# A change to a kernel

A Trainium2 kernel in raw Bass. Each change is traced through the code before it is run; then its result is given, and at the end why.

## The inputs

From the reference program:

~~~python
kernel_name = 'mk_gnn_resnorm_d1_gnn_r8_658456'
_drawn_inputs = setup_inputs
def setup_inputs(seed: int=0):
    np.random.seed(seed)
    _w = jnp.asarray
    def _rec_inputs():
        import jax
        import jax.numpy as jnp
        _gk = jax.random.key(seed)
        x = -0.0005121 + 1.001 * jax.random.normal(jax.random.fold_in(_gk, 1), (12500, 64), jnp.float32)
        src = jax.random.randint(jax.random.fold_in(_gk, 2), (400000,), 0, 12500, jnp.int32)
        dst = jnp.minimum((12500 * jax.random.uniform(jax.random.fold_in(_gk, 3), (400000,)) ** 2.0).astype(jnp.int32), 99999)
        _o = jnp.argsort(dst, stable=True)
        src = src[_o]
        dst = dst[_o]
        edge_attr_64 = -9.77346e-05 + 0.999888 * jax.random.normal(jax.random.fold_in(_gk, 12), (400000, 64), jnp.float32)
        return (x, src, dst, edge_attr_64)
    x, src, dst, edge_attr_64 = _rec_inputs()
    def _L0_gnn_setup():
        import jax, jax.numpy as jnp
        import numpy as np
        N_NODES = 6250
        N_EDGES = 100000
        NDIM_IN = 64
        EDIM = 64
        NDIM_OUT = 64
        key = jax.random.key(seed)
        ks = jax.random.split(key, 8)
        def xav(k, shape):
            fan_in, fan_out = (shape[0], shape[-1])
            std = np.sqrt(2.0) * np.sqrt(2.0 / (fan_in + fan_out))
            return jax.random.normal(k, shape, dtype=jnp.float32) * std
        return {'nfeats': jax.random.normal(ks[0], (N_NODES, NDIM_IN), dtype=jnp.float32), 'efeats': jax.random.normal(ks[1], (N_EDGES, EDIM), dtype=jnp.float32), 'W_ne': xav(ks[2], (NDIM_IN + EDIM, NDIM_OUT)), 'W_attn': xav(ks[3], (2 * NDIM_IN + EDIM, 1)), 'b_attn': jnp.zeros((1,), dtype=jnp.float32), 'W_out': xav(ks[4], (NDIM_IN + NDIM_OUT, NDIM_OUT)), 'src': jax.random.randint(ks[5], (N_EDGES,), 0, N_NODES, dtype=jnp.int64 if jax.config.jax_enable_x64 else jnp.int32), 'dst': jax.random.randint(ks[6], (N_EDGES,), 0, N_NODES, dtype=jnp.int64 if jax.config.jax_enable_x64 else jnp.int32)}
    _L0_gnn_all = _L0_gnn_setup()
    _L0_gnn_in = {k: v for k, v in _L0_gnn_all.items() if k in ('W_ne', 'W_attn', 'b_attn', 'W_out')}
    del _L0_gnn_all
    return {'x': x, 'src': src, 'dst': dst, 'edge_attr_64': edge_attr_64, 'L0_gnn_W_ne': _L0_gnn_in['W_ne'], 'L0_gnn_W_attn': _L0_gnn_in['W_attn'], 'L0_gnn_b_attn': _L0_gnn_in['b_attn'], 'L0_gnn_W_out': _L0_gnn_in['W_out']}
def setup_inputs(seed=0):
    import zlib
    import numpy as np
    out = dict(_drawn_inputs(seed))
    spreads = {}
    factors = {}
    for name, (base, spread) in spreads.items():
        noise = np.random.default_rng([zlib.crc32(name.encode()), seed]).standard_normal(out[name].shape)
        drawn = base * np.exp(spread * noise) if base else spread * noise
        out[name] = jnp.asarray(drawn.astype(out[name].dtype))
    for name, factor in factors.items():
        out[name] = (out[name] * factor).astype(out[name].dtype)
    return out
~~~

## The kernel

This version passes the check below. Parts that the changes do not touch are left out, as marked.

~~~python
from contextlib import ExitStack
import concourse.bass as bass
from concourse import mybir
F32 = mybir.dt.float32
I32 = mybir.dt.int32
U32 = mybir.dt.uint32
ALU = mybir.AluOpType
ACT = mybir.ActivationFunctionType
AX = mybir.AxisListType.X
AXY = mybir.AxisListType.XY
P = 128
J = 8
ST = P * J
RING = 10
# ... lines 15 to 17 left out
F = 64
# ... lines 19 to 25 left out
EPS = 1e-5
FAR = 2.0 ** 48
UNSEEN = 1e24
KEEP = 1e30
# ... lines 30 to 35 stand in the diff
    NL = N - (NB - 1) * P
    NT = -(-E // ST)
    JL = (E - (NT - 1) * ST) // P
    TURNS = (NT - 1) // RING
    PAIRS = NB // 2
    YT = YS = 7
# ... lines 42 to 49 stand in the diff
    chunks = [(b, min(CB, NB - b)) for b in range(0, NB, CB)]
    ctx = ExitStack()
    with ctx:
        def sb(name, shape, dt=F32):
            return ctx.enter_context(nc.sbuf_tensor(name, shape, dt))
        def ps(name, shape, dt=F32):
            return ctx.enter_context(nc.psum_tensor(name, shape, dt))
        def sem(name):
            return ctx.enter_context(nc.semaphore(name))
        bounds_i = nc.dram_tensor("bounds_i", (TC * P, 2), I32, kind="Internal").ap()
        bounds_f = nc.dram_tensor("bounds_f", (TC * P, 2), F32, kind="Internal").ap()
        scores = nc.dram_tensor("scores", (2, ST), F32, kind="Internal").ap()
        ident = sb("ident", [P, P])
        pcol_i = sb("pcol_i", [P, 1], I32)
        pcol = sb("pcol", [P, 1])
        wcol_i = sb("wcol_i", [P, NB + 1], I32)
# ... lines 66 to 75 left out
        xt = sb("xt", [P, NB, F])
        y1 = sb("y1", [P, NB + 2, F])
        y0 = y1[:, 2:NB + 2, :]
# ... lines 79 to 81 left out
        V = sb("V", [P, LEADIN + RING * SLOT + (J - 1) * XW + 2 * (EF_AT - J + 1) - SLOT])
        Vs = V[:, LEADIN:LEADIN + RING * SLOT].rearrange("p (s w) -> p s w", w=SLOT)
        Vx = Vs[:, :, 0:J * XW].rearrange("p s (j w) -> p s j w", w=XW)
        Ve = Vs[:, :, EF_AT:EF_AT + J * F].rearrange("p s (j f) -> p s j f", f=F)
        srcs = sb("srcs", [P, RING, J], U32)
# ... lines 87 to 93 stand in the diff
        keep = sb("keep", [P, NT, 2])
        low = sb("low", [P, TC, 2])
        low_i = sb("low_i", [P, TC, 4], I32)
        bi = sb("bi", [P, TC, 2], I32)
        bf = sb("bf", [P, TC, 2])
        prod = sb("prod", [P, J * 2 * F])
        u = sb("u", [P, 2, J])
# ... lines 101 to 114 left out
        zs = sb("zs", [P, P])
        zTs = sb("zTs", [P, P])
        fl = sb("fl", [P, BACK])
        fm = sb("fm", [P, BACK])
        fv = sb("fv", [P, BACK])
        fs = sb("fs", [P, BACK])
        rs = sb("rs", [P, BACK])
        ro = sb("ro", [P, GROUP, F])
        fy = prod[:, 0:BACK * F]
        fr = prod[:, BACK * F:2 * BACK * F]
        fout = sb("fout", [P, GROUP, F])
        nidlast = sb("nidlast", [P, 1])
# ... lines 127 to 134 stand in the diff
        dst_t = raw[:, 0:TC * ST].rearrange("p (c e) -> p c e", c=TC)
        psE = ps("psE", [P, ST])
        psS = ps("psS", [P, ST])
# ... lines 138 to 143 left out
        z_out = psM[:, P:P + F]
# ... lines 145 to 156 left out
        trip_in = sem("trip_in")
# ... lines 158 to 195 left out
        table = sem("table")
# ... lines 197 to 201 left out
        fin_rl = sem("fin_rl")
        fin_y = sem("fin_y")
        fin_r = sem("fin_r")
# ... lines 205 to 211 stand in the diff
        scaled = sem("scaled")
        rows_out = [sem(f"rows_out{q}") for q in range(GROUP)]
        late_out = sem("late_out")
# ... lines 215 to 217 left out
        back_var = sem("back_var")
        back_std = sem("back_std")
# ... lines 220 to 223 left out
        def edge_rows(dram, t):
            return dram[bass.ds(t * ST, ST)] if not isinstance(t, int) else dram[t * ST:(t + 1) * ST]
        @block.sync
        def _(sp):
            full = NT - 1
            def load_src(t, s):
                sp.dma_start(srcs[:, s, :], edge_rows(src, t).rearrange("(p j) -> p j", j=J).bitcast(U32)).then_inc(idx_in[s], 16)
            def load_ef(t, s):
                sp.dma_start(Ve[:, s, :, :], (ef[bass.ds(t * ST, ST), :]).rearrange("(p j) f -> p j f", j=J)).then_inc(ef_in[s], 16)
            def load_dst(t, r):
                sp.dma_start(dbc[:, r, :], edge_rows(dst, t).rearrange("(a e) -> a e", a=1).broadcast_to((P, ST))).then_inc(d_in[r], 16)
            def store_scores(n, r):
                sp.wait_ge(u_done, n + 1)
                sp.dma_start(scores[r, :].rearrange("(p j) -> p j", j=J), u[:, r, :]).then_inc(u_out, 16)
            def spread_scores(n, r):
                sp.wait_ge(u_out, 16 * n + 16)
                sp.dma_start(ubc[:, r, :], scores[r:r + 1, :].broadcast_to((P, ST))).then_inc(u_in[r], 16)
            for s in range(2):
                load_src(s, s)
            sp.dma_start(wa[:, :], w_att.rearrange("a b -> b a").broadcast_to((P, 3 * F))).then_inc(w_in, 16)
            sp.dma_start(ba[:, :], b_att.rearrange("(a b) -> a b", a=1).broadcast_to((P, 1))).then_inc(w_in, 16)
# ... lines 245 to 255 left out
            sp.wait_ge(bounds_ready, 2)
            sp.dma_start(bounds_i.rearrange("(c p) k -> p c k", p=P), bi[:, :, :]).then_inc(bounds_out, 16)
            sp.dma_start(bounds_f.rearrange("(c p) k -> p c k", p=P), bf[:, :, :]).then_inc(bounds_out, 16)
# ... lines 259 to 265 stand in the diff
                spread_scores(n, n)
            for s in range(6, RING):
                load_ef(s, s)
# ... lines 269 to 272 left out
            def step(k, s):
                t, n, r = RING * k + s, RING * k + (s - RING + LEAD), (s + LEAD) % 2
                store_scores(n, r)
                load_dst(n, r)
                spread_scores(n, r)
                if not isinstance(k, int) or s + AHEAD < RING:
                    ahead = (s + AHEAD) % RING
                    sp.wait_ge(h_in[ahead], 16 * J * (k + (1 if s + AHEAD >= RING else 0)))
                    load_src(t + AHEAD, ahead)
                sp.wait_ge(v_free[s], freed(s, k))
                load_ef(t, s)
            for s in range(AHEAD):
                sp.wait_ge(h_in[s], 16 * J)
# ... lines 286 to 293 stand in the diff
                sp.wait_ge(rows_out[q - 1], 16 * (m + 3) if q else 16 * (m + 2))
                sp.wait_ge(scaled, m + 2)
                sp.dma_start(out[bass.ds(at * P, P), :], ro[:, q, :]).then_inc(rows_out[q], 16)
            with sp.Fori(1, YT + 2) as k:
                for s in range(RING):
                    step(k, s)
            sp.wait_ge(table, 1)
            with sp.Fori(YT + 2, TURNS - 1) as k:
# ... lines 302 to 325 stand in the diff
            sp.wait_ge(u_done, full + 1)
            sp.dma_start(scores[full % 2, 0:JL * P].rearrange("(p j) -> p j", j=JL), u[:, full % 2, 0:JL]).then_inc(u_out, 16)
            sp.wait_ge(dnone_set, 1)
            sp.dma_start(dbc[:, full % 2, 0:JL * P], dst[full * ST:E].rearrange("(a e) -> a e", a=1).broadcast_to((P, JL * P))).then_inc(d_in[full % 2], 16)
# ... lines 330 to 339 stand in the diff
            sp.wait_ge(out_done, 32)
        @block.gpsimd
        def _(pool):
# ... lines 343 to 351 left out
            def gather(s, n):
                for j in range(n):
                    nc.gpsimd.indirect_dma_start(Vx[:, s, j, 1:XW], None, x[:, :],
                                                 bass.IndirectOffsetOnAxis(ap=srcs[:, s, j:j + 1], axis=0)).then_inc(h_in[s], 16)
            for s in range(RING):
                pool.wait_ge(idx_in[s], 16)
                gather(s, J)
            if TURNS > 1:
                arrived = pool.alloc_register("arrived")
                behind = pool.alloc_register("behind")
                with pool.Fori(1, TURNS) as k:
                    pool.reg_mov(arrived, 16 * k + 16)
                    indices = pool.snap(arrived)
                    pool.reg_mov(behind, k + 1)
                    passed = pool.snap(behind)
                    for s in range(RING):
# ... lines 368 to 370 left out
                        gather(s, J)
            pool.wait_ge(idx_in[0], 16 * TURNS + 16)
            pool.wait_ge(v_free[0], TURNS)
            gather(0, JL)
        @block.scalar
        def _(act):
            full = NT - 1
            for c in range(TC):
# ... lines 379 to 381 left out
            pl = full - (TC - 1) * P
            act.dma_start(dst_t[pl:pl + 1, TC - 1, :], dst[E - ST:E].rearrange("(p e) -> p e", e=ST)).then_inc(dt_in, 16)
            for c, (b, n) in enumerate(chunks):
# ... lines 385 to 388 left out
                if m:
                    act.dma_start(xt[:, b:b + m, 0:F], x[b * P:(b + m) * P, :].rearrange("(b p) f -> p b f", p=P)).then_inc(x_in[c], 16)
                if last:
                    act.dma_start(xt[0:NL, NB - 1, 0:F], x[(NB - 1) * P:N, :]).then_inc(xr_in, 16)
# ... lines 393 to 402 left out
            def y_pair(n):
                act.wait_ge(y_ready, n + 2)
                nc.scalar.copy(xsT[:, :], xT_y)
                nc.scalar.copy(y1[:, bass.ds(2 * n, 2), :].rearrange("p b f -> p (b f)"), y_out).then_inc(y_copied, 1)
            def x_pair(n):
                nc.scalar.copy(xs[:, :], xt[:, bass.ds(2 * n, 2), :].rearrange("p b f -> p (b f)")).then_inc(xs_ready, 1)
            act.sem_inc(y_copied, 1)
            g = act.alloc_register("g_act")
            coming = [act.alloc_register(f"coming_count_act{i}") for i in range(RING)]
            act.reg_mov(g, 1)
# ... lines 413 to 415 left out
            def supertile(k, s, ahead):
                t = RING * k + s
                windows = act.snap(coming[s], min_val=1, max_val=NB)
# ... lines 419 to 422 left out
                with act.Fori(0, windows) as w:
                    act.wait_ge(lowf_in, 16)
                    if ahead:
                        nc.scalar.activation(nbias[:, :], nidbias[:, bass.ds(t, 1)], ACT.Identity, bias=wshift[:, bass.ds(w, 1)]).then_inc(nbias_done, 1)
                    else:
                        here = act.snap(at_block, min_val=0, max_val=NB - 1)
                        nc.scalar.activation(nbias[:, :], nidlast[:, :], ACT.Identity, bias=wshift[:, bass.ds(here, 1)]).then_inc(nbias_done, 1)
                    act.wait_ge(nbias_done, g)
                    nc.scalar.activation(psS[:, :], dbc[:, s % 2, :], ACT.Square, bias=nbias[:, 0:1], scale=FAR).then_inc(sq_done, 1)
                    weights_out(0)
                    weights_out(1)
                    if not ahead:
                        act.wait_ge(z_turned, late)
                        nc.scalar.copy(zTs[:, :], zT_ps).then_inc(z_copied, 1)
                        act.wait_ge(scaled, late_rows)
                        rows = act.snap(of_block, min_val=0, max_val=NB - 3)
                        act.dma_start(out[bass.ds(rows * P, P), :], ro[:, GROUP - 1, :]).then_inc(late_out, 16)
                        act.reg_add(late_rows, late_rows, 1)
                        act.reg_add(sent, sent, 16)
                    act.wait_ge(nn_done, g)
                    nc.scalar.activation(ebias[:, :], wnode[:, :], ACT.Identity, bias=nn[:, 0:1], scale=-1.0).then_inc(ebias_done, 1)
                    act.wait_ge(ebias_done, g)
                    nc.scalar.activation(psE[:, :], um[:, :], ACT.Exp, bias=ebias[:, 1:2], scale=SLOPE)
                    nc.scalar.activation(zb[:, :], um[:, :], ACT.Exp, bias=ebias[:, 0:1]).then_inc(e_done, 1)
                    act.wait_ge(rescaled, g)
                    nc.scalar.activation(alpha[:, :], half[:, bass.ds(t, 1), :].rearrange("p a k -> p (a k)"), ACT.Exp, scale=ebias[:, 2:3]).then_inc(alpha_done, 1)
                    if not ahead:
# ... lines 450 to 462 stand in the diff
                for s in range(RING):
                    if s < YS:
                        x_pair(YS * k + s)
# ... lines 466 to 471 stand in the diff
                    supertile(k, s, True)
# ... lines 473 to 491 stand in the diff
            act.wait_ge(scaled, late_rows)
            rows = act.snap(of_block, min_val=0, max_val=NB - 3)
            act.dma_start(out[bass.ds(rows * P, P), :], ro[:, GROUP - 1, :]).then_inc(late_out, 16)
            act.reg_add(sent, sent, 16)
            act.wait_ge(back_turned, 1)
            nc.scalar.copy(pT[:, 0, :], psT[:, 0, :])
# ... lines 498 to 504 stand in the diff
            def step(ins):
                steps[0] += 1
                ins.then_inc(dve_step, 1)
                dve.wait_ge(dve_step, steps[0])
            nc.vector.memset(wo_xx[:, :], 0.0).then_inc(wo_cleared, 1)
            nc.vector.memset(xt[:, NB - 1, :], 0.0).then_inc(xpad, 1)
# ... lines 511 to 518 left out
            nc.vector.memset(slopes[:, 2:3], 0.0)
            nc.vector.memset(low[:, :, :], 0.0)
            nc.vector.memset(xsT[:, :], 0.0)
# ... lines 522 to 528 stand in the diff
                step(nc.vector.tensor_tensor(prod[:, 0:n * F].rearrange("p (b f) -> p b f", f=F), xt[:, b:b + n, 0:F],
                                             wa[:, w * F:(w + 1) * F].unsqueeze(1).broadcast_to((P, n, F)), ALU.mult))
                return nc.vector.tensor_reduce(dest, prod[:, 0:n * F].rearrange("p (b f) -> p b f", f=F), AX, ALU.add)
            loads = sum(1 for c in range(TC) if min(P, NT - 1 - c * P) > 0) + 1
            dve.wait_ge(dt_in, 16 * loads)
            for c in range(TC):
                n = min(P, NT - c * P)
                step(nc.vector.tensor_reduce(low[0:n, c, 0:1], dst_t[0:n, c, :], AX, ALU.min))
                step(nc.vector.tensor_reduce(low[0:n, c, 1:2], dst_t[0:n, c, :], AX, ALU.max))
# ... lines 538 to 544 left out
            nc.vector.tensor_scalar(bi[:, :, 1:2], low_i[:, :, 3:4], 1.0, None, ALU.add).then_inc(bounds_ready, 1)
            nc.vector.tensor_copy(bf[:, :, 1:2], low_i[:, :, 2:3])
            nc.vector.tensor_scalar(bf[:, :, 0:1], low_i[:, :, 1:2], float(P), None, ALU.mult).then_inc(bounds_ready, 1)
# ... lines 548 to 554 left out
            step(nc.vector.tensor_scalar(node[:, 0:NB, 0], node[:, 0:NB, 0], ba[:, 0:1], -1.0, ALU.add, ALU.mult))
            step(nc.vector.tensor_scalar(node[:, 0:NB, 1], node[:, 0:NB, 0], SLOPE, None, ALU.mult))
            def edge_product(s):
                for k, rows in enumerate((Vx[:, s, :, 1:XW], Ve[:, s, :, :])):
                    last = nc.vector.tensor_tensor(prod[:, k * J * F:(k + 1) * J * F].rearrange("p (j f) -> p j f", f=F), rows,
                                                   wa_v[:, k:k + 1, :].broadcast_to((P, J, F)), ALU.mult)
                return last
            def edge_score(i):
                return nc.vector.tensor_reduce(u[:, i, :], prod[:, :].rearrange("p (k j f) -> p j k f", k=2, f=F), AXY, ALU.add)
            dve.wait_ge(wa_copied, 1)
            for s in range(2):
                dve.wait_ge(ef_in[s], 16)
                dve.wait_ge(h_in[s], 16 * J)
# ... lines 568 to 570 left out
            nc.vector.memset(acc[:, 0:TC * ST], 0.0).then_inc(acc_cleared, 1)
# ... lines 572 to 574 left out
            step(nc.vector.tensor_scalar(wshift[:, :], wshift[:, :], -P * FAR, None, ALU.mult))
            dve.wait_ge(lowf_in, 16)
            step(nc.vector.tensor_scalar(half[:, :, 1], lowf[:, :, 1], pcol[:, 0:1], None, ALU.is_gt))
            step(nc.vector.tensor_scalar(half[:, :, 0], half[:, :, 1], -1.0, 1.0, ALU.mult, ALU.add))
            step(nc.vector.scalar_tensor_tensor(nidbias[:, :], half[:, :, 1], float(P), lowf[:, :, 0], ALU.mult, ALU.add))
            step(nc.vector.tensor_scalar(nidbias[:, :], nidbias[:, :], pcol[:, 0:1], -FAR, ALU.add, ALU.mult))
            step(nc.vector.tensor_scalar(nidlast[:, :], half[:, NT - 1:NT, 1], float(P), pcol[:, 0:1], ALU.mult, ALU.add))
            step(nc.vector.tensor_scalar(nidlast[:, :], nidlast[:, :], -FAR, None, ALU.mult))
            step(nc.vector.tensor_scalar(keep[:, :, :], half[:, :, :], -KEEP, KEEP, ALU.mult, ALU.add))
# ... lines 584 to 588 left out
            dve.sem_inc(turned, 1)
            dve.sem_inc(e_done, 1)
            dve.sem_inc(alpha_done, 1)
# ... lines 592 to 605 stand in the diff
            scored = dve.alloc_register("scored")
            produced = dve.alloc_register("produced")
            coming_block = [dve.alloc_register(f"coming_block{i}") for i in range(RING)]
            coming_count = [dve.alloc_register(f"coming_count{i}") for i in range(RING)]
            dve.reg_mov(g, 1)
            for i in range(LAG + 1):
                dve.reg_mov(tile_of[i], 0)
                dve.reg_mov(block_of[i], 0)
            shares = psS[:, 0:2 * AW].rearrange("p (k w) -> p k w", k=2)
            def offsets():
                return (dve.snap(block_of[0], min_val=0, max_val=NB - 1), dve.snap(tile_of[2], min_val=0, max_val=NT - 1),
# ... lines 617 to 620 left out
            def share_out(tb):
                dve.wait_ge(turned, g)
                nc.vector.tensor_tensor(shares, psG[:, 0:AW].unsqueeze(1).broadcast_to((P, 2, AW)),
                                        half[:, bass.ds(tb, 1), :].rearrange("p a k -> p (a k)").unsqueeze(2).broadcast_to((P, 2, AW)), ALU.mult).then_inc(merged, 1)
            def merge(bb):
                dve.wait_ge(merged, g)
                nc.vector.tensor_tensor(accv[:, bass.ds(bb, 2), :], accv[:, bass.ds(bb, 2), :], shares, ALU.add).then_inc(added, 1)
            def rescale(bb):
                dve.wait_ge(added, g)
                nc.vector.tensor_tensor(accv[:, bass.ds(bb, 2), :], accv[:, bass.ds(bb, 2), :], alpha[:, :].unsqueeze(2).broadcast_to((P, 2, AW)), ALU.mult).then_inc(rescaled, 1)
            def pass_on():
                for i in range(LAG, 0, -1):
                    dve.reg_mov(tile_of[i], tile_of[i - 1])
                    dve.reg_mov(block_of[i], block_of[i - 1])
                dve.reg_add(block_of[0], block_of[0], 1)
                dve.reg_add(g, g, 1)
            fe = dve.alloc_register("finishing")
            fp = dve.alloc_register("preparing")
            finish = [dve.alloc_register(f"finish{q}") for q in range(GROUP + 2)]
# ... lines 640 to 650 stand in the diff
                nc.vector.reciprocal(fl[:, 0:1], fl[:, 0:1]).then_inc(fin_rl, 1)
                dve.wait_ge(fin_rl, fp)
                nc.vector.tensor_scalar(zs[:, :], accv[:, b, 1:1 + 2 * F].rearrange("p b f -> p (b f)"), fl[:, 0:1], None, ALU.mult).then_inc(zs_ready, 1)
                dve.reg_add(fp, fp, 1)
# ... lines 655 to 674 stand in the diff
                dve.wait_ge(z_turned, fp)
                finish_block(dve.snap(finish[q], min_val=0, max_val=NB - 3), q, fe)
# ... lines 677 to 706 stand in the diff
                dve.sem_inc(table, 1)
            def supertile(k, s, left, y_steps=None, finishing=False):
                t = RING * k + s
                s2, k2 = (s + 2) % RING, k + (s + 2) // RING
                r = s % 2
                dve.reg_mov(block_of[0], coming_block[s])
                dve.reg_mov(tile_of[0], t)
                dve.reg_mov(scored, 16 * (RING // 2 * k + s // 2) + 16)
                with dve.Fori(0, coming_count[s]):
                    b, tb, bb, bb1 = offsets()
                    ts = bass.ds(t, 1)
                    if left == 0:
                        prepare(dve.snap(of_block, min_val=0, max_val=LAST - 1))
# ... lines 720 to 722 left out
                    nc.vector.tensor_tensor(picked[:, :, :], node[:, bass.ds(b, 2), :],
                                            half[:, ts, :].rearrange("p a k -> p (a k)").unsqueeze(2).broadcast_to((P, 2, 3)), ALU.mult).then_inc(wn0, 1)
                    dve.wait_ge(wn0, g)
                    nc.vector.tensor_tensor(wnode[:, :], picked[:, 0, :], picked[:, 1, :], ALU.add)
# ... lines 727 to 729 left out
                    nc.vector.tensor_tensor_reduce(out=um[:, :], in0=ubc[:, r, :], in1=psS[:, :], scale=1.0, scalar=-3e38,
                                                   op0=ALU.subtract, op1=ALU.max, accum_out=cmax[:, :]).then_inc(cmax_done, 1)
                    dve.wait_ge(cmax_done, g)
                    nc.vector.scalar_tensor_tensor(bounds[:, :], slopes[:, :], cmax[:, 0:1], wnode[:, :], ALU.mult, ALU.add).then_inc(bounds_done, 1)
                    dve.wait_ge(bounds_done, g)
                    nc.vector.tensor_reduce(nn[:, :], bounds[:, :], AX, ALU.min).then_inc(nn_done, 1)
                    dve.wait_ge(nn_done, g)
                    nc.vector.scalar_tensor_tensor(node[:, bass.ds(b, 2), 2], keep[:, ts, :].rearrange("p a k -> p (a k)"), nn[:, 0:1], node[:, bass.ds(b, 2), 2],
                                                   ALU.add, ALU.min).then_inc(node_set, 1)
                    share_out(tb)
                    merge(bb)
                    rescale(bb1)
                    if left == 0 or finishing and s % 2 == 1:
                        dve.reg_mov(settled, g)
# ... lines 744 to 757 stand in the diff
                    done = t + 3 if isinstance(t, int) else produced
                    dve.wait_ge(ef_in[s2], 16 * k2 + 16)
                    if not isinstance(t, int):
                        dve.reg_mov(produced, t + 3)
                    dve.wait_ge(h_in[s2], 16 * J * k2 + 16 * (J if left != 2 else JL))
                    if y_steps is not None:
                        dve.wait_ge(y_ready, y_steps + 1)
                    edge_product(s2).then_inc(prod_done, 1)
# ... lines 766 to 798 stand in the diff
            dve.reg_add(of_block, at_block, -BACK)
            dve.reg_alu(of_block, of_block, 0, ALU.max)
            supertile(TURNS, 0, 0)
# ... lines 802 to 812 left out
            dve.sem_inc(all_merged, 1)
            scale_late()
            rows = y0[:, LAST:NB, :]
            def wide(a):
                return a[:, :].rearrange("p (b f) -> p b f", f=F)
            def spread(a):
                return a[:, :].unsqueeze(2).broadcast_to((P, BACK, F))
# ... lines 820 to 822 left out
            step(nc.vector.tensor_tensor(wide(fy), psE[:, 0:BACK * F].rearrange("p (b f) -> p b f", f=F), spread(fl), ALU.mult))
            step(nc.vector.tensor_tensor(wide(fy), wide(fy), rows, ALU.add))
            step(nc.vector.scalar_tensor_tensor(wide(fr), wide(fy), 0.0, xt[:, LAST:NB, :], ALU.max, ALU.add))
# ... lines 826 to 833 stand in the diff
        @block.tensor
        def _(pe):
# ... lines 836 to 849 left out
            g = pe.alloc_register("g_pe")
            coming = [pe.alloc_register(f"coming_pe{i}") for i in range(RING)]
            pe.reg_mov(g, 2)
            pe.sem_inc(y_ready, 1)
# ... lines 854 to 858 left out
            def multiply(i, s, n):
                for j in range(4 * i, min(n, 4 * i + 4)):
                    last = nc.tensor.matmul(psG[:, 0:AW], pT[:, i, (j - 4 * i) * P:(j - 4 * i + 1) * P],
                                            V[:, LEADIN + s * SLOT + XW * j:LEADIN + s * SLOT + XW * j + 2 * (EF_AT - j)].rearrange("p (k w) -> p k w", k=2)[:, :, 0:XW],
# ... lines 863 to 869 stand in the diff
                turn(1, n).then_inc(turned, 1)
                pe.wait_ge(merged, g)
# ... lines 872 to 875 left out
                pe.reg_add(g, g, 1)
            def z_multiply():
                return nc.tensor.matmul(z_out, zTs[:, :], wz[:, :], start=True, stop=True)
            def z_turn():
                return nc.tensor.transpose(zT_ps, zs[:, :], ident[:, :])
            def z_step(k, q):
                pe.wait_ge(prod_done, RING * k + 2 * q + 4)
                pe.wait_ge(z_copied, GROUP * (k - YT) + q + 1)
                z_multiply().then_inc(z_done, 1)
                pe.wait_ge(zs_ready, GROUP * (k - YT) + q + 1)
                z_turn().then_inc(z_turned, 1)
            def supertile(t, s, ahead):
                with pe.Fori(0, coming[s]):
                    if not ahead:
                        pe.wait_ge(zs_ready, late)
                        z_turn().then_inc(z_turned, 1)
                        pe.reg_add(late, late, 1)
                        pe.wait_ge(z_copied, late)
                        z_multiply().then_inc(z_done, 1)
# ... lines 895 to 901 stand in the diff
                    if s < YS:
                        pe.wait_ge(prod_done, RING * k + s + 3)
# ... lines 904 to 906 left out
            pe.wait_ge(prod_done, RING * YT + 2)
            y_multiply().then_inc(y_ready, 1)
            pe.wait_ge(table, 1)
            with pe.Fori(YT, TURNS) as k:
                counts(k)
# ... lines 912 to 915 left out
            late = pe.alloc_register("late_pe")
            pe.load(coming[0:1], ends[0:1, 1:2])
            pe.reg_mov(late, EVENTS + 1)
            supertile(NT - 1, 0, False)
# ... lines 920 to 947 left out
~~~

## The check

Each version is built for the chip and then run in the instruction-level simulator with its race detector on. The run must end, and the outputs must be finite and agree with the reference within bounds. A version can fail by a data race, a semaphore race, a deadlock, NaN or inf, wrong values, a read of memory that it has not written, or a refusal by the build. The simulator fills memory that was never written with NaN and refuses most reads of bytes that still belong to an earlier tile.

## Change 1, to the kernel above

~~~diff
--- before.py
+++ after.py
@@ -30,6 +30,7 @@
 TINY = 1e-30
 CB = 14
 BACK = 6
+WIDE = 28
 def graph_attention(nc, x, src, dst, ef, w_ne, w_att, b_att, w_out, out):
     N, E = x.shape[0], src.shape[0]
     NB = -(-N // P)
@@ -42,8 +43,8 @@
     TC = -(-NT // P)
     EVENTS = (TURNS - YT) * RING // 2
     LAST = NB - BACK
-    assert NT + 3 * EVENTS <= J * 2 * F
     GROUP = RING // 2
+    assert NT + 3 * EVENTS + GROUP + 1 <= J * 2 * F and 2 * RING + GROUP + 2 < WIDE
     assert TURNS * RING == NT - 1 and JL * P + (NT - 1) * ST == E and 4 < JL < J
     assert E >= ST and 4 < BACK <= 8 and 0 < LAST and TURNS > YT + 2
     assert YT * YS == PAIRS and 2 * PAIRS == NB and YS <= RING and YT < TURNS - 1
@@ -87,7 +88,8 @@
         dbc = sb("dbc", [P, 2, ST], I32)
         ubc = sb("ubc", [P, 2, ST])
         dnone = sb("dnone", [P, ST - JL * P], I32)
-        trip = sb("trip", [1, TC * P * 2], I32)
+        trip = sb("trip", [1, (TURNS + 1) * WIDE], I32)
+        turns = trip[:, :].rearrange("a (k w) -> a k w", w=WIDE)
         lowf = sb("lowf", [P, NT, 2])
         nidbias = sb("nidbias", [P, NT])
         half = sb("half", [P, NT, 2])
@@ -127,8 +129,10 @@
         firsts = prod[0:1, 0:NT]
         ones = prod[0:1, NT:NT + EVENTS]
         reach = prod[0:1, NT + EVENTS:NT + 2 * EVENTS]
-        final = prod[0:1, NT + 2 * EVENTS:NT + 3 * EVENTS]
-        fint = sb("fint", [1, EVENTS + GROUP + 1], I32)
+        order = prod[0:1, NT + 2 * EVENTS:NT + 3 * EVENTS + GROUP + 1]
+        final = order[:, 3:3 + EVENTS]
+        epsv = sb("epsv", [P, 1])
+        junk = sb("junk", [P, 1])
         ends_f = sb("ends_f", [1, 2])
         ends = sb("ends", [1, 2], I32)
         raw = acc[:, :].bitcast(I32)
@@ -205,7 +209,6 @@
         fin_m = sem("fin_m")
         fin_c = sem("fin_c")
         fin_s = sem("fin_s")
-        fin_w = sem("fin_w")
         fin_q = sem("fin_q")
         std_ready = sem("std_ready")
         rs_ready = sem("rs_ready")
@@ -259,7 +262,8 @@
             for s in range(3, 6):
                 load_ef(s, s)
             sp.wait_ge(bounds_out, 32)
-            sp.dma_start(trip[:, :], bounds_i.rearrange("t k -> (t k)").rearrange("(a b) -> a b", a=1)).then_inc(trip_in, 16)
+            sp.dma_start(turns[:, 0:TURNS, 0:2 * RING], bounds_i[0:NT - 1, :].rearrange("t k -> (t k)").rearrange("(a k w) -> a k w", a=1, w=2 * RING)).then_inc(trip_in, 16)
+            sp.dma_start(turns[:, TURNS, 0:2], bounds_i[NT - 1:NT, :]).then_inc(trip_in, 16)
             sp.dma_start(lowf[:, :, :], bounds_f[0:NT, :].rearrange("t k -> (t k)").rearrange("(a b) -> a b", a=1).broadcast_to((P, NT * 2)).rearrange("p (t k) -> p t k", k=2)).then_inc(lowf_in, 16)
             for n in range(2):
                 store_scores(n, n)
@@ -286,8 +290,8 @@
                 load_src(RING + s, s)
             blocks = [sp.alloc_register(f"block_sp{q}") for q in range(GROUP)]
             def finished(k):
-                at = GROUP * (k - YT - 2)
-                sp.load(blocks, fint[0:1, bass.ds(at, GROUP)] if not isinstance(k, int) else fint[0:1, at:at + GROUP])
+                at = WIDE * (k - 2) + 2 * RING
+                sp.load(blocks, trip[0:1, bass.ds(at, GROUP)] if not isinstance(k, int) else trip[0:1, at:at + GROUP])
             def store_rows(k, q):
                 m = k - YT - 2
                 at = sp.snap(blocks[q], min_val=0, max_val=NB - 3)
@@ -302,24 +306,24 @@
                 finished(k)
                 for s in range(RING):
                     step(k, s)
-                    if 0 < s <= GROUP:
-                        store_rows(k, s - 1)
+                    if 3 <= s < 3 + GROUP:
+                        store_rows(k, s - 3)
             finished(TURNS - 1)
             for s in range(RING):
                 if s == RING - AHEAD:
                     sp.wait_ge(h_in[0], 16 * J * TURNS)
                     sp.dma_start(srcs[:, 0, 0:JL], src[full * ST:E].rearrange("(p j) -> p j", j=JL).bitcast(U32)).then_inc(idx_in[0], 16)
                 step(TURNS - 1, s)
-                if 0 < s <= GROUP:
-                    store_rows(TURNS - 1, s - 1)
+                if 3 <= s < 3 + GROUP:
+                    store_rows(TURNS - 1, s - 3)
             finished(TURNS)
             for s in range(RING - LEAD):
                 n = full - RING + LEAD + s
                 store_scores(n, n % 2)
                 load_dst(n, n % 2)
                 spread_scores(n, n % 2)
-                if 0 < s <= GROUP:
-                    store_rows(TURNS, s - 1)
+                if 2 <= s < 2 + GROUP:
+                    store_rows(TURNS, s - 2)
                 if s == 0:
                     sp.wait_ge(v_free[0], TURNS)
                     sp.dma_start(Ve[:, 0, 0:JL, :], ef[full * ST:E, :].rearrange("(p j) f -> p j f", j=JL)).then_inc(ef_in[0], 16)
@@ -330,10 +334,10 @@
             sp.dma_start(dbc[:, full % 2, JL * P:ST], dnone[:, :]).then_inc(d_in[full % 2], 16)
             spread_scores(full, full % 2)
             finished(TURNS + 1)
-            for q in range(GROUP):
+            for q in range(GROUP - 1):
                 store_rows(TURNS + 1, q)
             for q in range(GROUP):
-                sp.wait_ge(rows_out[q], 16 * (TURNS - YT) + 32)
+                sp.wait_ge(rows_out[q], 16 * (TURNS - YT) + (32 if q < GROUP - 1 else 16))
             sp.wait_ge(back_rows, 1)
             sp.dma_start(out[LAST * P:(NB - 1) * P, :].rearrange("(b p) f -> p b f", p=P), y0[:, LAST:NB - 1, :]).then_inc(out_done, 16)
             sp.dma_start(out[(NB - 1) * P:N, :], y0[0:NL, NB - 1, :]).then_inc(out_done, 16)
@@ -450,13 +454,14 @@
                         act.reg_add(of_block, at_block, -BACK)
                         act.reg_alu(of_block, of_block, 0, ALU.max)
                         act.reg_add(at_block, at_block, 1)
-                        act.wait_ge(fin_q, late)
-                        nc.scalar.activation(fs[:, GROUP - 1:GROUP], fv[:, GROUP - 1:GROUP], ACT.Sqrt).then_inc(std_ready, 1)
+                        act.wait_ge(fin_q, late_var)
+                        nc.scalar.activation(fs[:, GROUP - 1:GROUP], fv[:, GROUP - 1:GROUP], ACT.Sqrt, bias=epsv[:, 0:1], scale=1.0 / F).then_inc(std_ready, 1)
+                        act.reg_add(late_var, late_var, 1)
                         act.reg_add(late, late, 1)
                     act.reg_add(g, g, 1)
             def counts(k):
-                act.load(coming, trip[0:1, bass.ds(2 * RING * k, 2 * RING)].rearrange("a (t k) -> a t k", k=2)[:, :, 1])
-            act.wait_ge(trip_in, 16)
+                act.load(coming, trip[0:1, bass.ds(WIDE * k, 2 * RING)].rearrange("a (t k) -> a t k", k=2)[:, :, 1])
+            act.wait_ge(trip_in, 32)
             act.wait_ge(node_set, 1)
             with act.Fori(0, YT) as k:
                 counts(k)
@@ -466,6 +471,11 @@
                     supertile(k, s, True)
                     if s < YS:
                         y_pair(YS * k + s)
+            def deviations(n, q, m):
+                act.wait_ge(fin_q, n)
+                nc.scalar.activation(fs[:, q:q + m], fv[:, q:q + m], ACT.Sqrt, bias=epsv[:, 0:1], scale=1.0 / F).then_inc(std_ready, 1)
+                nc.scalar.activation(junk[:, :], epsv[:, :], ACT.Exp)
+            act.wait_ge(table, 1)
             with act.Fori(YT, TURNS) as k:
                 counts(k)
                 for s in range(RING):
@@ -473,19 +483,21 @@
                     if s % 2:
                         act.wait_ge(z_turned, GROUP * (k - YT) + s // 2 + 2)
                         nc.scalar.copy(zTs[:, :], zT_ps).then_inc(z_copied, 1)
-                act.wait_ge(fin_q, GROUP * (k - YT) + GROUP + 1)
-                nc.scalar.activation(fs[:, 0:GROUP], fv[:, 0:GROUP], ACT.Sqrt).then_inc(std_ready, 1)
+                    if s == 1:
+                        deviations(k - YT + 1, 0, GROUP)
             act.wait_ge(z_done, EVENTS + 1)
             act.wait_ge(y_ready, PAIRS + 2)
             nc.scalar.copy(y1[:, NB:NB + 2, :].rearrange("p b f -> p (b f)"), y_out).then_inc(y_copied, 1)
-            at_block, late, late_rows, of_block, sent = (act.alloc_register(n) for n in ("at_block", "late_act", "late_rows", "of_block_act", "sent"))
+            deviations(TURNS - YT + 1, 0, GROUP)
+            at_block, late, late_rows, late_var, of_block, sent = (act.alloc_register(n) for n in ("at_block", "late_act", "late_rows", "late_var", "of_block_act", "sent"))
             act.reg_mov(sent, 16)
             act.wait_ge(table, 1)
             act.load([at_block, coming[0]], ends[0:1, 0:2])
-            act.load([of_block], fint[0:1, EVENTS - 1:EVENTS])
+            act.load([of_block], trip[0:1, WIDE * (TURNS - 1) + 2 * RING + GROUP - 1:WIDE * (TURNS - 1) + 2 * RING + GROUP])
             act.reg_mov(late, EVENTS + 2)
             act.reg_mov(late_rows, TURNS - YT + 2)
-            act.wait_ge(rows_out[GROUP - 1], 16 * (TURNS - YT) + 32)
+            act.reg_mov(late_var, TURNS - YT + 2)
+            act.wait_ge(rows_out[GROUP - 1], 16 * (TURNS - YT) + 16)
             supertile(TURNS, 0, False)
             weights_out(0)
             weights_out(1)
@@ -498,7 +510,7 @@
             nc.scalar.copy(pT[:, 1, 0:(BACK - 4) * P], psT[:, 1, 0:(BACK - 4) * P]).then_inc(back_copied, 1)
             act.wait_ge(late_out, sent)
             act.wait_ge(back_var, 1)
-            nc.scalar.activation(fs[:, :], fv[:, :], ACT.Sqrt).then_inc(back_std, 1)
+            nc.scalar.activation(fs[:, :], fv[:, :], ACT.Sqrt, bias=epsv[:, 0:1], scale=1.0 / F).then_inc(back_std, 1)
         @block.vector
         def _(dve):
             steps = [0]
@@ -522,7 +534,7 @@
             nc.vector.memset(zTs[:, :], 0.0)
             nc.vector.memset(fout[:, :, :], 0.0)
             nc.vector.memset(fs[:, :], 1.0)
-            nc.vector.memset(fint[:, :], 0)
+            nc.vector.memset(epsv[:, :], EPS)
             step(nc.vector.memset(u[:, :, :], 0.0))
             nc.vector.memset(acc[:, TC * ST:], 0.0).then_inc(acc_cleared, 1)
             def dot(b, n, w, dest):
@@ -592,14 +604,13 @@
             dve.sem_inc(prod_done, 2)
             dve.sem_inc(z_done, 1)
             dve.sem_inc(z_turned, 1)
+            dve.sem_inc(fin_r, 1)
             dve.sem_inc(z_copied, 1)
-            dve.sem_inc(std_ready, 1)
-            dve.sem_inc(fin_q, 1)
             for q in range(GROUP):
                 dve.sem_inc(rows_out[q], 32)
             dve.wait_ge(acc_cleared, 2)
             dve.sem_inc(node_set, 1)
-            dve.wait_ge(trip_in, 16)
+            dve.wait_ge(trip_in, 32)
             g = dve.alloc_register("g_dve")
             tile_of = [dve.alloc_register(f"t_{i}_before") for i in range(LAG + 1)]
             block_of = [dve.alloc_register(f"b_{i}_before") for i in range(LAG + 1)]
@@ -640,11 +651,14 @@
             dve.reg_mov(fe, 1)
             dve.reg_mov(fp, 1)
             settled = dve.alloc_register("settled")
+            ff = dve.alloc_register("folding")
+            dve.reg_mov(ff, 1)
             fd = dve.alloc_register("scaling")
             dve.reg_mov(fd, 1)
             def prepare(f):
                 b = bass.ds(f, 1)
                 dve.wait_ge(z_turned, fp)
+                dve.wait_ge(fin_r, fe)
                 dve.wait_ge(rescaled, settled)
                 nc.vector.tensor_scalar(fl[:, 0:1], accv[:, b, 0], TINY, None, ALU.max).then_inc(fin_l, 1)
                 dve.wait_ge(fin_l, fp)
@@ -655,20 +669,21 @@
             def finish_block(f, q, product):
                 b = bass.ds(f, 1)
                 dve.wait_ge(z_done, product)
-                nc.vector.tensor_tensor(fy[:, 0:F], z_out, y0[:, b, :].rearrange("p b f -> p (b f)"), ALU.add).then_inc(fin_y, 1)
+                nc.vector.tensor_tensor(zs[:, 0:F], z_out, y0[:, b, :].rearrange("p b f -> p (b f)"), ALU.add).then_inc(fin_y, 1)
                 dve.wait_ge(fin_y, fe)
-                nc.vector.scalar_tensor_tensor(fr[:, 0:F], fy[:, 0:F], 0.0, xt[:, b, :].rearrange("p b f -> p (b f)"), ALU.max, ALU.add).then_inc(fin_r, 1)
+                nc.vector.scalar_tensor_tensor(fout[:, q, :], zs[:, 0:F], 0.0, xt[:, b, :].rearrange("p b f -> p (b f)"), ALU.max, ALU.add).then_inc(fin_r, 1)
+                dve.reg_add(fe, fe, 1)
+            def fold(q, n):
+                squares = prod[:, 0:n * F].rearrange("p (b f) -> p b f", f=F)
                 dve.wait_ge(fin_r, fe)
-                nc.vector.tensor_reduce(fm[:, 0:1], fr[:, 0:F], AX, ALU.add).then_inc(fin_m, 1)
-                dve.wait_ge(fin_m, fe)
-                nc.vector.scalar_tensor_tensor(fout[:, q, :], fm[:, 0:1].broadcast_to((P, F)), -1.0 / F, fr[:, 0:F], ALU.mult, ALU.add).then_inc(fin_c, 1)
-                dve.wait_ge(fin_c, fe)
-                nc.vector.tensor_tensor(fy[:, 0:F], fout[:, q, :], fout[:, q, :], ALU.mult).then_inc(fin_s, 1)
-                dve.wait_ge(fin_s, fe)
-                nc.vector.tensor_reduce(fv[:, q:q + 1], fy[:, 0:F], AX, ALU.add).then_inc(fin_w, 1)
-                dve.wait_ge(fin_w, fe)
-                nc.vector.tensor_scalar(fv[:, q:q + 1], fv[:, q:q + 1], 1.0 / F, EPS, ALU.mult, ALU.add).then_inc(fin_q, 1)
-                dve.reg_add(fe, fe, 1)
+                nc.vector.tensor_reduce(fm[:, q:q + n], fout[:, q:q + n, :], AX, ALU.add).then_inc(fin_m, 1)
+                dve.wait_ge(fin_m, ff)
+                nc.vector.scalar_tensor_tensor(ro[:, q:q + n, :], fm[:, q:q + n].unsqueeze(2).broadcast_to((P, n, F)), -1.0 / F, fout[:, q:q + n, :], ALU.mult, ALU.add).then_inc(fin_c, 1)
+                dve.wait_ge(fin_c, ff)
+                nc.vector.tensor_tensor(squares, ro[:, q:q + n, :], ro[:, q:q + n, :], ALU.mult).then_inc(fin_s, 1)
+                dve.wait_ge(fin_s, ff)
+                nc.vector.tensor_reduce(fv[:, q:q + n], squares, AX, ALU.add).then_inc(fin_q, 1)
+                dve.reg_add(ff, ff, 1)
             def finish_one(k, q):
                 dve.wait_ge(y_ready, PAIRS + 2)
                 dve.wait_ge(y_copied, PAIRS + 1)
@@ -677,30 +692,30 @@
             def scale(q, n):
                 nc.vector.reciprocal(rs[:, q:q + n], fs[:, q:q + n]).then_inc(rs_ready, 1)
                 dve.wait_ge(rs_ready, fd)
-                nc.vector.tensor_tensor(ro[:, q:q + n, :], fout[:, q:q + n, :], rs[:, q:q + n].unsqueeze(2).broadcast_to((P, n, F)), ALU.mult).then_inc(scaled, 1)
+                nc.vector.tensor_tensor(ro[:, q:q + n, :], ro[:, q:q + n, :], rs[:, q:q + n].unsqueeze(2).broadcast_to((P, n, F)), ALU.mult).then_inc(scaled, 1)
                 dve.reg_add(fd, fd, 1)
-            def scale_group(k):
-                dve.wait_ge(std_ready, k - YT + 1)
+            def fold_group(k):
                 for q in range(GROUP):
                     dve.wait_ge(rows_out[q], 16 * (k - YT + 1))
-                scale(0, GROUP)
+                fold(0, GROUP)
             def scale_late():
                 dve.wait_ge(std_ready, late_std)
-                dve.wait_ge(late_out, late)
                 scale(GROUP - 1, 1)
                 dve.reg_add(late_std, late_std, 1)
-                dve.reg_add(late, late, 16)
             def tabulate():
-                step(nc.vector.tensor_copy(firsts[:, :], trip[0:1, 0:2 * NT].rearrange("a (t k) -> a t k", k=2)[:, :, 0]))
+                step(nc.vector.tensor_copy(firsts[:, 0:NT - 1].rearrange("a (k t) -> a k t", t=RING), turns[:, 0:TURNS, 0:2 * RING:2]))
+                step(nc.vector.tensor_copy(firsts[:, NT - 1:NT], turns[:, TURNS, 0:1]))
                 d = 1
                 while d < NT:
                     step(nc.vector.tensor_tensor(firsts[:, 0:NT - d], firsts[:, 0:NT - d], firsts[:, d:NT], ALU.min))
                     d *= 2
                 step(nc.vector.memset(ones[:, :], 1.0))
+                step(nc.vector.memset(order[:, :], 0.0))
                 step(nc.vector.tensor_scalar(reach[:, :], firsts[:, RING * YT:RING * YT + 2 * EVENTS:2], float(NB - 3), None, ALU.min))
                 step(nc.vector.tensor_tensor_scan(final[:, :], ones[:, :], reach[:, :], 0.0, ALU.add, ALU.min))
-                step(nc.vector.tensor_copy(fint[:, 3:EVENTS + 3], final[:, :]))
-                step(nc.vector.tensor_copy(ends_f[:, 1:2], trip[0:1, 2 * NT - 2:2 * NT - 1]))
+                for j in range(GROUP + 2):
+                    step(nc.vector.tensor_copy(turns[:, YT:TURNS, 2 * RING + j], order[:, j:j + EVENTS:GROUP]))
+                step(nc.vector.tensor_copy(ends_f[:, 1:2], turns[:, TURNS, 0:1]))
                 step(nc.vector.tensor_scalar(ends_f[:, 0:1], final[:, EVENTS - 3:EVENTS - 2], float(BACK - 2), ends_f[:, 1:2], ALU.add, ALU.min))
                 step(nc.vector.tensor_scalar(ends_f[:, 1:2], ends_f[:, 0:1], -1.0, float(NB), ALU.mult, ALU.add))
                 step(nc.vector.tensor_copy(ends[:, :], ends_f[:, :]))
@@ -744,14 +759,22 @@
                     pass_on()
                     if left == 0:
                         finish_block(dve.snap(of_block, min_val=0, max_val=LAST - 1), GROUP - 1, product)
+                        dve.wait_ge(late_out, late)
+                        fold(GROUP - 1, 1)
+                        dve.reg_add(late, late, 16)
                         dve.reg_add(product, product, 1)
                         dve.reg_add(at_block, at_block, 1)
                         dve.reg_add(of_block, at_block, -BACK)
                         dve.reg_alu(of_block, of_block, 0, ALU.max)
                 if finishing and s == 0:
-                    scale_group(k)
+                    fold_group(k)
+                if finishing and s == 3:
+                    dve.wait_ge(std_ready, k - YT + 1)
+                    scale(0, GROUP)
                 if finishing and s % 2 == 0:
                     finish_one(k, s // 2)
+                if finishing and s == 0:
+                    dve.wait_ge(fin_q, k - YT + 1)
                 if finishing and s % 2 == 1:
                     prepare(dve.snap(finish[s // 2 + 2], min_val=0, max_val=NB - 3))
                 if left >= 2:
@@ -766,33 +789,31 @@
                     dve.wait_ge(prod_done, done)
                     edge_score(r).then_inc(u_done, 1)
                     dve.wait_ge(u_done, done)
-            def counts(k):
-                dve.load([r for pair in zip(coming_block, coming_count) for r in pair], trip[0:1, bass.ds(2 * RING * k, 2 * RING)])
-            def finished(k):
-                at = GROUP * (k - YT)
-                dve.load(finish, fint[0:1, bass.ds(at, GROUP + 2)] if not isinstance(k, int) else fint[0:1, at:at + GROUP + 2])
+            def counts(k, more=()):
+                n = 2 * RING + len(more)
+                dve.load([r for pair in zip(coming_block, coming_count) for r in pair] + list(more),
+                         trip[0:1, bass.ds(WIDE * k, n)] if not isinstance(k, int) else trip[0:1, WIDE * k:WIDE * k + n])
             with dve.Fori(0, YT) as k:
                 counts(k)
                 for s in range(RING):
                     supertile(k, s, RING, YS * k + min(s, YS))
             tabulate()
             with dve.Fori(YT, TURNS - 1) as k:
-                counts(k)
-                finished(k)
+                counts(k, finish)
                 for s in range(RING):
                     supertile(k, s, RING, PAIRS + 1 if s == 0 else None, True)
-            counts(TURNS - 1)
-            finished(TURNS - 1)
+            counts(TURNS - 1, finish)
             for s in range(RING):
                 supertile(TURNS - 1, s, RING - s, None, True)
             dve.sem_inc(prod_done, 1)
             dve.wait_ge(y_copied, PAIRS + 2)
-            scale_group(TURNS)
+            fold_group(TURNS)
+            dve.wait_ge(std_ready, TURNS - YT + 1)
+            scale(0, GROUP - 1)
             at_block, of_block, late, late_std, product = (dve.alloc_register(n) for n in ("at_block_dve", "of_block_dve", "late_dve", "late_std", "product"))
             dve.load([coming_block[0], coming_count[0]], ends[0:1, 0:2])
-            dve.wait_ge(rows_out[GROUP - 1], 16 * (TURNS - YT) + 32)
             dve.sem_inc(late_out, 16)
-            dve.reg_mov(late, 16)
+            dve.reg_mov(late, 32)
             dve.reg_mov(late_std, TURNS - YT + 1)
             dve.reg_mov(product, EVENTS + 2)
             dve.reg_mov(at_block, coming_block[0])
@@ -826,8 +847,7 @@
             step(nc.vector.tensor_reduce(fm[:, :], wide(fr), AX, ALU.add))
             step(nc.vector.scalar_tensor_tensor(rows, spread(fm), -1.0 / F, wide(fr), ALU.mult, ALU.add))
             step(nc.vector.tensor_tensor(wide(fy), rows, rows, ALU.mult))
-            step(nc.vector.tensor_reduce(fv[:, :], wide(fy), AX, ALU.add))
-            nc.vector.tensor_scalar(fv[:, :], fv[:, :], 1.0 / F, EPS, ALU.mult, ALU.add).then_inc(back_var, 1)
+            nc.vector.tensor_reduce(fv[:, :], wide(fy), AX, ALU.add).then_inc(back_var, 1)
             dve.wait_ge(back_std, 1)
             step(nc.vector.reciprocal(rs[:, :], fs[:, :]))
             nc.vector.tensor_tensor(rows, rows, spread(rs), ALU.mult).then_inc(back_rows, 1)
@@ -863,7 +883,7 @@
                                             start=(j == 0), stop=(j == n - 1))
                 return last
             def counts(k):
-                pe.load(coming, trip[0:1, bass.ds(2 * RING * k, 2 * RING)].rearrange("a (t k) -> a t k", k=2)[:, :, 1])
+                pe.load(coming, trip[0:1, bass.ds(WIDE * k, 2 * RING)].rearrange("a (t k) -> a t k", k=2)[:, :, 1])
             def window(s, n):
                 pe.wait_ge(mx_done, g)
                 turn(0, n)
@@ -895,7 +915,7 @@
                     window(s, J if ahead else JL)
                 if not isinstance(t, int):
                     pe.sem_inc(v_free[(s - 1) % RING], 1)
-            pe.wait_ge(trip_in, 16)
+            pe.wait_ge(trip_in, 32)
             with pe.Fori(0, YT) as k:
                 counts(k)
                 for s in range(RING):
~~~

### Trace

**Step 1. The diff in order.**
- Constants: `WIDE = 28`; the assert now covers `GROUP + 1` more words of `prod`.
- `trip` becomes `[1, (TURNS+1)*WIDE]` with view `turns`; `fint` goes, its content moves to columns 20..26 of each turn.
- `order`, `epsv`, `junk` are added and `final` becomes a part of `order`; `fin_w` is dropped.
- SP: two DMAs fill `trip` (`trip_in` 32); `finished` reads `trip`; row stores shift by two steps; the last group stores only q = 0..3.
- ACT: Sqrt takes `bias=epsv, scale=1/F`; `deviations` moves to s == 1; `late_var` is new; the `rows_out[GROUP-1]` wait falls from +32 to +16.
- DVE: `finish_block` uses `zs` as scratch and writes `fout`; `fold` and `scale` work on `ro`; the initial increments and late counts change; `dve.wait_ge(rows_out[GROUP - 1], ... + 32)` goes.
- PE: new `trip` stride and `trip_in` 32.

**Step 2. Sizes.** N=12500 and E=400000 give NB=98, NT=391, TURNS=39, JL=5, LAST=92, GROUP=5, EVENTS=(39-7)*5=160. The assert needs 391+480+6=877 <= 1024 and 27 < 28. `trip` has 40*28=1120 words. The first DMA moves 390*2=780=39*20 words, the second two words. SBUF growth is small.

**Step 3. Is the table the same?** `order` has 166 words, with `final` at 3..162 and zeros elsewhere. Column 20+j of turns 7..38 receives `order[j : j+160 : 5]`, 32 words; j=6 ends at 161. DVE reads 2*10+7=27 words from 28k, which gives `order[5(k-7)+q]`. SP reads row k-2: at k=9 this is row 7, at k=40 row 38. ACT's `of_block` reads row 38, q=4, that is `order[159]`. These agree with the old `fint` indices. SP and ACT wait for `table` before they read the new columns, and each copy is closed by `step`, which covers DVE's own loads.

**Step 4. Can the new scratch in `zs` meet PE's transpose?** Finish m waits `z_turned >= fp` with fp=m, so transpose m-1 has ended. Prepare m then waits `fin_r >= fe`; `fin_r` starts at 1, so m finishes give m+1 = fe. In the late window `z_done >= product` (162 first) stands behind a multiply that PE issues after `z_copied`, which ACT signals after `z_turned`. `zs` is safe on both paths.

**Step 5. `fold`, `fout`, `prod`, `ro`.** At s == 0 `fold_group` waits `rows_out[q] >= 16*(k-6)`: 16 and 32 for k=7, 8 (initial 32), and 48 for k=9, after the first store. `fout` is consumed before `fin_c`, ahead of `finish_one(k, 0)`. `squares` in `prod` is closed by `wait_ge(fin_q, k - YT + 1)` before `edge_product`.

**Step 6. Does the Sqrt hand-over hang?** ACT waits `fin_q >= k-6` at s=1; the fold came at s=0. DVE waits `std_ready` at s=3, after ACT's s=1. After the loop `fin_q` and `std_ready` reach 33. Late: the first `scale_late` wants 33, ACT then wants `fin_q` 34, supplied by the late fold. Each value is met. Variance is sum/F + EPS inside Sqrt, the same formula. The wide `scale(0, GROUP - 1)` leaves q=4 for one scaling by `scale_late`, and `scaled` goes 33, 34, matching `late_rows` = 34.

**Step 7. SP's delayed stores.** For turn 40, m=31 needs `scaled >= 33`, given by `scale(0, 4)`. The store at k=38, s=7 precedes the ubc data for tile 381, but DVE produces everything it waits for by tile 379. The exact value of `LEAD` is left out. No cycle appears in the printed lines.

**Step 8. Are the last SP stores ordered with ACT's late stores to `out`?** SP issues `store_rows(TURNS + 1, q)` for q=0..3. Each waits on the previous one's `rows_out`, so these are ordered among themselves. Formerly q=4 ended this chain, and ACT waited `rows_out[GROUP - 1] >= 16*32+32 = 544`, which covered all five. Now ACT waits 528 = 32 + 16*31, which only covers m=30. The DVE wait on 544 is gone too.

**Step 9. Do the rows overlap?** `dst` is sorted 12500*u², so tile t starts near block 97.66*(1024t/400000)². For `reach[i]` at tile 70+2i: tile 374 gives 89.5, 376 gives 90.5, 378 gives 91.4, 380 gives 92.4, 382 gives 93.4, 384 gives 94.4. The sampling spread is about 0.05 block. The cap of +1 per event does not bind here beyond these values. So `order[155..159]` = 89, 90, 91, 92, 93. SP's last group writes blocks 89, 90, 91, 92.

The final tile's minimum lies near 97.2, so `ends[0]` = min(94+4, 97) = 97 with one window (96 and two windows if an unseen line caps it). ACT first stores block 93. It then sets `of_block = at_block - BACK` = 91, and after the window issues `act.dma_start(out[bass.ds(rows * P, P), :], ro[:, GROUP - 1, :])` to block 91. With the cap, blocks 90 and 91 are both stored. SP's q=2 store also writes block 91.

**Step 10. Does another wait order them?** ACT's final store waits `scaled >= late_rows`. DVE reaches that through `std_ready` and `late_out`, and `late_out` counts only ACT's own stores and the initial 16. SP's q=2 completion raises only `rows_out[2]`, which SP alone waits for at that value. SP's finishing waits on `rows_out` protect the tail rows, not ACT's store. Issue time gives no help: the Trainium skill's DMA page states that the completion semaphore is the ordering an author has. The two writes to rows 91*128..91*128+127 are unordered.

**Step 11. Remaining places.** `fold(GROUP - 1, 1)` waits `late_out >= 32`, ACT's first store, before it overwrites `ro[:, 4, :]`. The tail's rows 92..97 are ordered after block 93 by `act.wait_ge(late_out, sent)`, `back_std` and `back_rows`. ACT's `junk` write has no reader. `epsv` is set at the start of DVE.

**Step 12. Weighing.** The table, the scratch reuse and the counts hold. The fault is the lost ordering between SP's last group and ACT's late store in `out`. The overlap follows from the drawn distribution with a wide margin. The bytes may well be equal; the expected report is a DRAM write-write race, not wrong values.

Verdict before the run: it fails with a data race (chance of passing: 13 in 100).

### Result

The version failed with a data race.

~~~text
RaceCondition: Single-core race (core 0)
WRITE(out_0_dram) without proper synchronization with prior op WRITE(out_0_dram) that updates rows_out2 to 544, but this WRITE only waited on rows_out2 >= 528. Both are SDMA packets (numbered per (queue, engine) ring, over the whole run, in the order their producers registered them): prior is packets on HWDGE queue of SP (qSPDynamicHW) engines 0,1,2,3,4,5,6,7,8,9,10,11,12,13,14,15 (#2124 on engine 0); current is packets on HWDGE queue of Activation (qActDynamicHW) engines 0,1,2,3,4,5,6,7,8,9,10,11,12,13,14,15 (#14 on engine 0): different DMA queues, and nothing but a waited semaphore orders pa [cut]
Prior Instruction I-1063 :  SP DMACopy out=[dt.float32@out_0_dram_set:R[SP_tmp_1061][[64, 128], [1, 64]], R64[SP_bcreg1_lo:SP_bcreg1_hi]] in=[dt.float32@ro_set+128:[[320, 128], [1, 64]], R64[SP_bcreg1_lo:SP_bcreg1_hi]] queue=qSPDynamicHW mode=Copy oob_is_err=True cce_op=AluOpType.bypass single_packet=False ant_dge_precooked=True  update:S[rows_out2]+=16
Current Instruction I-2877 : ACT DMACopy out=[dt.float32@out_0_dram_set:R[Activation_tmp_2875][[64, 128], [1, 64]], R64[Activation_bcreg1_lo:Activation_bcreg1_hi]] in=[dt.float32@ro_set+256:[[320, 128], [1, 64]], R64[Activation_bcreg1_lo:Activation_bcreg1_hi]] queue=qActDynamicHW mode=Copy oob_is_err=True cce_op=AluOpType.bypass single_packet=False ant_dge_precooked=True  update:S[late_out]+=16
~~~

## Trying a fix

Steps 8 to 10 found it. The prior write reads `ro_set+128` (slot 2) and raises `rows_out2` to 544; the current one reads `ro_set+256` (slot 4), raises `late_out`, and had only 528 behind it. ACT needs 544 from `rows_out[GROUP - 2]`, the last link of SP's chain.

~~~diff
--- before.py
+++ after.py
@@ -498,5 +498,5 @@
             act.reg_mov(late_rows, TURNS - YT + 2)
             act.reg_mov(late_var, TURNS - YT + 2)
-            act.wait_ge(rows_out[GROUP - 1], 16 * (TURNS - YT) + 16)
+            act.wait_ge(rows_out[GROUP - 2], 16 * (TURNS - YT) + 32)
             supertile(TURNS, 0, False)
             weights_out(0)
~~~

SP issues its last q = 3 store only after q = 2 reached 544, and so back through q = 0 and the previous group's slot 4. One wait for 544 on slot 3 therefore covers every SP row store before ACT's late ones. It can be met: ACT's last `deviations` precedes it and `scale(0, GROUP - 1)` supplies `scaled` 33 before the late window. Left-out lines or a race in the tail are the remaining risk. Chance of passing: 88 in 100.

The patched version passed the check.

The run confirms that the wait on `rows_out[GROUP - 2]` for 544 closes the race and that nothing hangs; the patched version was not run on a chip. It cures the fault and keeps SP's dropped store dropped. The wait stands before the late `supertile`, ahead of ACT's first late store, so ACT's part of the late window starts only after SP's last row stores have completed, as it did before the change. The printed code shows no second place to mend.

## Why change 1 failed

The rule is that of two DMAs from the SP and ACT queues which write the same DRAM rows, from one queue or from two, the second may be issued only after a wait that covers the first one's full completion, directly or through a chain of such waits. It comes from the DMA page of the Trainium skill. Before the change, SP's chain ended with a q = 4 store, and ACT's wait on that slot's final count stood for the whole group. The change took away both the store and the count.

On a chip the two DMAs are unordered too, because the DMA page says the completion semaphore is the ordering an author has, and ACT does not wait for it here. Both stores seem to carry the same finished rows, so harm is uncertain (not run).

The trace in hindsight. Steps 8 to 10 decided it, and their argument holds.

Step 1 is false in part. "row stores shift by two steps" holds for `3 <= s < 3 + GROUP`, but the stores at k = TURNS = 39 move from `0 < s <= GROUP` to `2 <= s < 2 + GROUP`, one step. Its "columns 20..26 of each turn" is too wide as well: `tabulate` fills them only in `turns[:, YT:TURNS, ...]`, turns 7 to 38, as step 3 has it.

Step 2's "SBUF growth is small" is false for the printed tensors. `trip` grows by 96 words and `epsv` and `junk` add one each, but the dropped `fint` had 166, so the printed changes take 68 words per partition fewer, padding aside.

Step 7 leaned on the unprinted `LEAD`. The pass of the patched version settles the hang doubts of steps 6 and 7 in the simulator. One late window ran: with two, ACT would have stored block 90 first, which SP's q=1 store writes, but the report names `rows_out2`.

To carry over. When a change drops the last store of a semaphore chain and lowers the wait on it, list every earlier store which that final count covered. Then check whether a later DMA, from the same queue or another, reads or writes the rows that those stores write, and which wait still orders it after them.
